# A change to a kernel

A Trainium2 kernel in raw Bass. Each change is traced through the code before it is run; then its result is given, and at the end why.

## The inputs

From the reference program:

~~~python
kernel_name = 'mk_conv_seq_d1_conv_nchw512_b19259'
_drawn_inputs = setup_inputs
def setup_inputs(seed: int = 0):
    np.random.seed(seed)
    _w = jnp.asarray
    def _rec_inputs():
        import jax
        import jax.numpy as jnp
        _gk = jax.random.key(seed)
        x = 7.22e-05 + 1 * jax.random.normal(jax.random.fold_in(_gk, 1), (16, 512, 32, 32), jnp.float32)
        return x
    x = _rec_inputs()
    def _L0_conv_setup():
        import jax, jax.numpy as jnp
        import numpy as np
        C = 512
        NUM_HEADS = 8
        HEAD_DIM = C // NUM_HEADS
        GROUPS = 32
        EPS = 1e-05
        def _group_norm(x, w, b):
            N, Cc, H, W = x.shape
            xg = x.reshape(N, GROUPS, Cc // GROUPS, H, W)
            mean = xg.mean(axis=(2, 3, 4), keepdims=True)
            var = xg.var(axis=(2, 3, 4), keepdims=True)
            xg = (xg - mean) * jax.lax.rsqrt(var + EPS)
            return xg.reshape(N, Cc, H, W) * w[None, :, None, None] + b[None, :, None, None]
        key = jax.random.key(seed)
        ks = jax.random.split(key, 7)
        N, H, W = (16, 32, 32)
        x = jax.random.normal(ks[0], (N, C, H, W), dtype=jnp.float32)
        norm_w = jax.random.normal(ks[1], (C,), dtype=jnp.float32) * 0.02 + 1.0
        norm_b = jax.random.normal(ks[2], (C,), dtype=jnp.float32) * 0.02
        qkv_w = jax.random.normal(ks[3], (3 * C, C), dtype=jnp.float32) * (1.0 / np.sqrt(C))
        qkv_b = jax.random.normal(ks[4], (3 * C,), dtype=jnp.float32) * 0.02
        proj_w = jax.random.normal(ks[5], (C, C), dtype=jnp.float32) * (1.0 / np.sqrt(C))
        proj_b = jax.random.normal(ks[6], (C,), dtype=jnp.float32) * 0.02
        return {'x': x, 'norm_w': norm_w, 'norm_b': norm_b, 'qkv_w': qkv_w, 'qkv_b': qkv_b, 'proj_w': proj_w, 'proj_b': proj_b}
    _L0_conv_all = _L0_conv_setup()
    _L0_conv_in = {k: v for k, v in _L0_conv_all.items() if k in ('norm_w', 'norm_b', 'qkv_w', 'qkv_b', 'proj_w', 'proj_b', )}
    del _L0_conv_all
    return {
        "x": x,
        "L0_conv_norm_w": _L0_conv_in["norm_w"],
        "L0_conv_norm_b": _L0_conv_in["norm_b"],
        "L0_conv_qkv_w": _L0_conv_in["qkv_w"],
        "L0_conv_qkv_b": _L0_conv_in["qkv_b"],
        "L0_conv_proj_w": _L0_conv_in["proj_w"],
        "L0_conv_proj_b": _L0_conv_in["proj_b"],
    }
def setup_inputs(seed=0):
    import zlib
    import numpy as np
    out = dict(_drawn_inputs(seed))
    spreads = {}
    factors = {'L0_conv_norm_w': 8.0,
     'L0_conv_qkv_b': 2.894,
     'L0_conv_proj_b': 21.776,
     'L0_conv_norm_b': 2.891}
    for name, (base, spread) in spreads.items():
        noise = np.random.default_rng([zlib.crc32(name.encode()), seed]).standard_normal(out[name].shape)
        drawn = base * np.exp(spread * noise) if base else spread * noise
        out[name] = jnp.asarray(drawn.astype(out[name].dtype))
    for name, factor in factors.items():
        out[name] = (out[name] * factor).astype(out[name].dtype)
    return out
~~~

## The kernel

This version passes the check below. Parts that the changes do not touch are left out, as marked.

~~~python
from contextlib import ExitStack
import concourse.bass as bass
from concourse import mybir
N_IMG, C, S = 16, 512, 1024
HEADS, D = 8, 64
P128 = 128
KT = C // P128
PAIRS = HEADS // 2
ST = S // P128
TILES = 2 * ST
GRP = 8
GW = 256
HALF = 512
# ... lines 14 to 31 stand in the diff
def qkv_at(q, has_next):
    j = found(QKV_SLOTS, q)
    return None if j is None or (j >= 18 and not has_next) else (j // CHUNKS + 1, j % CHUNKS)
# ... lines 35 to 41 stand in the diff
        if (j := qkv_at(q, has_next)) is not None and j[1] % 2 == 0:
            out.append(("qkv", j[0], j[1] // 2))
        if (c := proj_at(q, has_prev)) is not None and c % 2 == 0:
# ... lines 45 to 51 left out
def build(nc, x, wqkvT, bqkv, wpT, bp, gnw, gnb, ident_in, avg_in, out):
# ... lines 53 to 58 left out
    with ExitStack() as ctx:
        def sb(name, shape, dt=fp32):
            return ctx.enter_context(nc.sbuf_tensor(name, shape, dt))
        def sem(name):
            return ctx.enter_context(nc.semaphore(name))
# ... lines 64 to 66 left out
        Q = sb("Q", [P128, 2, 2, S], f32r)
        K = sb("K", [P128, 2, 2, 2, S], f32r)
        V = sb("V", [P128, 2, ST, 2, 2 * D], f32r)
# ... lines 70 to 72 left out
        a_hi = sb("a_hi", [P128, KT, S], f32r)
        a_lo = sb("a_lo", [P128, KT, S], f32r)
        x_t = sb("x_t", [P128, 2, S])
# ... lines 76 to 81 stand in the diff
        avg = sb("avg", [P128, P128])
        b_qkv = sb("b_qkv", [P128, 3 * PAIRS])
        b_p = sb("b_p", [P128, KT])
# ... lines 85 to 88 left out
        rcp = sb("rcp", [P128, TILES])
        rT = sb("rT", [TILES, P128])
        bn6 = sb("bn6", [P128, KT, 2, 6])
        gsum = sb("gsum", [P128, KT])
        gdev4 = sb("gdev4", [P128, KT, 4])
        gmean = sb("gmean", [P128, KT])
        gdev = sb("gdev", [P128, KT])
        gvar = sb("gvar", [P128, KT])
        grs = sb("grs", [P128, KT])
        m_half = sb("m_half", [P128, KT])
        gn_a = sb("gn_a", [P128, KT])
        gn_c = sb("gn_c", [P128, KT])
        ps_s = ctx.enter_context(nc.psum_tensor("ps_s", [P128, 2, S], fp32))
        ps_t = ctx.enter_context(nc.psum_tensor("ps_t", [P128, S], fp32))
        ps_o = ctx.enter_context(nc.psum_tensor("ps_o", [P128, HALF], fp32))
        ps_f = ctx.enter_context(nc.psum_tensor("ps_f", [P128, HALF], fp32))
        scores_done = sem("scores_done")
        ptrans_done = sem("ptrans_done")
        pv_done = sem("pv_done")
        qkv_done = sem("qkv_done")
        vtrans_done = sem("vtrans_done")
        proj_done = sem("proj_done")
        rtrans_done = sem("rtrans_done")
# ... lines 112 to 118 stand in the diff
        h_hi_done = sem("h_hi_done")
# ... lines 120 to 126 stand in the diff
        rcopy_done = sem("rcopy_done")
        stat_done = sem("stat_done")
        gn_read = sem("gn_read")
        gn_done = sem("gn_done")
        h32_done = sem("h32_done")
        res_done = sem("res_done")
        w_lo_done = sem("w_lo_done")
# ... lines 134 to 139 stand in the diff
        half_set = sem("half_set")
        const_in = sem("const_in")
        w_raw_in = [sem(f"w_raw_in{i}") for i in range(4)]
# ... lines 143 to 148 stand in the diff
        res_in = [sem(f"res_in{i}") for i in range(RES)]
        res_out = [sem(f"res_out{i}") for i in range(RES)]
        block = ctx.enter_context(nc.Block())
        def over_images(eng, body):
            body(0, False, True)
            with eng.Fori(1, LAST) as n:
                body(n, True, True)
            body(LAST, True, False)
# ... lines 157 to 163 stand in the diff
            else:
                eng.wait_ge(proj_done, (n - 1) * PROJ + 2 * (kind[1] + 1))
        @block.sync
        def _(sp):
            sp.dma_start(ident[:], ident_in).then_inc(const_in, 16)
            sp.dma_start(avg[:], avg_in).then_inc(const_in, 16)
            sp.dma_start(b_qkv[:], bqkv).then_inc(const_in, 16)
            sp.dma_start(b_p[:], bp).then_inc(const_in, 16)
            sp.dma_start(gn_w[:], gnw).then_inc(const_in, 16)
            sp.dma_start(gn_b[:], gnb).then_inc(const_in, 16)
            def load_x(m, use):
                k, s = use % KT, use % 2
                if use in (0, 1):
                    if not (isinstance(m, int) and m == 0):
                        sp.wait_ge(h_lo_done, KT * m - 1 + use)
                elif use < 6:
                    sp.wait_ge(stat_done, KT * m + use - 1)
                else:
                    sp.wait_ge(h_lo_done, KT * m + use - 5)
                sp.dma_start(x_t[:, s, :], x[m, k * P128:(k + 1) * P128, :]).then_inc(x_in[s], 16)
            def load_w_raw(b):
# ... lines 185 to 190 left out
                if b >= 4:
                    sp.wait_ge(w_lo_done, b - 3)
                dst = prob[:, (b % 4) // 2, (b % 2) * HALF:(b % 2 + 1) * HALF]
                sp.dma_start(dst.rearrange("p (k o) -> p k o", k=KT),
                             src.rearrange("(k p) o -> p k o", p=P128)).then_inc(w_raw_in[b % 4], 16)
            def store_w(b):
                sp.wait_ge(w_hi_done, b + 1)
                sp.wait_ge(w_lo_done, b + 1)
                sp.dma_start(w_scr[b], w_stage(b).bitcast(fp32)).then_inc(w_stored[b % WSTAGE], 16)
# ... lines 200 to 209 stand in the diff
                sp.wait_ge(r_out, (P + 1) * 16)
                if not (isinstance(P, int) and P == 0):
                    sp.wait_ge(mul_done, P)
                sp.dma_start(R[0:D, :], r_scr[par, 0:1, :].broadcast_to((D, S))).then_inc(r_in, 16)
                sp.dma_start(R[D:P128, :], r_scr[par, 1:2, :].broadcast_to((D, S))).then_inc(r_in, 16)
            def res_use(m, c):
                return c % RES, m * (PROJ // RES) + c // RES + 1
            def load_res(m, c):
                s, uses = res_use(m, c)
                if not (isinstance(m, int) and m == 0 and c < RES):
                    sp.wait_ge(res_out[s], (uses - 1) * 16)
                mt, half = c // 2, c % 2
                sp.dma_start(res[:, s, :], x[m, mt * P128:(mt + 1) * P128, half * HALF:(half + 1) * HALF]
                             ).then_inc(res_in[s], 16)
            def store_res(m, c):
                s, _ = res_use(m, c)
                mt, half = c // 2, c % 2
                sp.wait_ge(res_done, m * PROJ + c + 1)
# ... lines 228 to 240 left out
            load_x(0, 7)
            for s in range(WSTAGE):
                sp.wait_ge(w_stored[s], 16 * (3 * PAIRS + KT) // WSTAGE)
            for b in range(3):
# ... lines 245 to 252 stand in the diff
            def body(n, has_prev, has_next):
                blocks = block_list(has_prev, has_next)
                following = ([("qkv", 1, 0), ("qkv", 1, 1)] if has_next else [("proj", 0), ("proj", 1)])
                blocks_from = blocks + following
                def load_after(local):
# ... lines 258 to 263 left out
                    else:
                        slot = (16 * N_IMG - 4 + nxt - len(blocks)) % WRING
                    load_w(w_block(blocks_from[nxt]), slot)
# ... lines 267 to 283 stand in the diff
                            load_x(n + 1, k)
                        if (k := found(X_SLOTS, q)) is not None:
                            load_x(n + 1, KT + k)
            over_images(sp, body)
            spread_r(PAIRS * N_IMG - 1, 1)
            for c in range(RES):
                load_res(LAST, c)
            for m in range(WRING, KT):
                block_freed(sp, LAST + 1, ("proj", m - WRING))
                load_w(3 * PAIRS + m, (16 * N_IMG - 4 + m) % WRING)
            for c in range(PROJ):
                store_res(LAST, c)
                if c + RES < PROJ:
                    load_res(LAST, c + RES)
            for s in range(RES):
# ... lines 299 to 304 stand in the diff
                    pe.wait_ge(*fill_free[0])
                fill_free[0] = freed_by
            def three_passes(w, hi, lo, cols):
                steps = [(k, wh, mov) for k in range(KT) for wh, mov in ((0, hi), (0, lo), (1, hi))]
                for j, (k, wh, mov) in enumerate(steps):
                    last = nc.tensor.matmul(ps_f[:], w_ring[:, w, wh, k, :], mov[:, k, cols],
                                            start=(j == 0), stop=(j == len(steps) - 1))
                return last
            def qkv_chunk(P, c, ring, loads):
# ... lines 314 to 320 stand in the diff
                pe.wait_ge(h_lo_done, (m + 1) * KT)
            def proj_chunk(m, c, ring, loads):
                if c == 0:
                    pe.wait_ge(a_hi_done, (m + 1) * PAIRS)
                    pe.wait_ge(a_lo_done, (m + 1) * PAIRS)
                if c % 2 == 0:
                    pe.wait_ge(w_in[ring], loads * 16)
                half = c % 2
                take_fill_bank((res_done, m * PROJ + c + 1))
# ... lines 330 to 356 stand in the diff
                        last = nc.tensor.matmul(ps_s[:, i % 2, half * HALF:(half + 1) * HALF],
                                                Q[:, par, hd, t * P128:(t + 1) * P128],
                                                K[:, par, hd, hl, half * HALF:(half + 1) * HALF],
                                                start=(hl == 0), stop=(hl == 1))
                last.then_inc(scores_done, 1)
# ... lines 362 to 368 stand in the diff
                    for j, pt in enumerate((pt_hi, pt_lo)):
                        last = nc.tensor.matmul(ps_o[:, 0:GW], V[:, par, t, g // 4, :], pt[:, g % 2, t, :],
                                                start=(t == 0 and j == 0), stop=(t == ST - 1 and j == 1))
# ... lines 372 to 424 stand in the diff
        @block.scalar
        def _(act):
            def exp_tile(P, par, i):
                act.wait_ge(max_done, P * TILES + i + 1)
                if i == 0 and not (isinstance(P, int) and P < 2):
                    act.wait_ge(rcp_done, P - 1)
                nc.scalar.activation(prob[:, i % 2, :], ps_s[:, i % 2, :], ACT.Exp, bias=nmax[:, i % 2:i % 2 + 1],
                                     accum_out=rsum[:, par, i:i + 1]).then_inc(exp_done, 1)
            def pt_hi_tile(P, i):
                act.wait_ge(ptrans_done, P * TILES + i + 1)
                g = i // 2
                if i % 2 == 0 and (g >= 2 or not (isinstance(P, int) and P == 0)):
# ... lines 437 to 458 stand in the diff
                    nc.scalar.copy(o_tmp[0:D, :], ps_o[D:P128, 0:GW]).then_inc(o_copy_done, 1)
                else:
                    nc.scalar.copy(o_tmp[D:P128, :], ps_o[0:D, 0:GW]).then_inc(o_copy_done, 1)
            def a_hi_pair(P, p):
                act.wait_ge(mul_done, P + 1)
                if p == 0 and not (isinstance(P, int) and P == 0):
                    act.wait_ge(proj_done, P * 2)
                nc.scalar.copy(a_hi[:, p, :], U[:, p, :]).then_inc(a_hi_done, 1)
            def h_hi_tile(m, k):
                act.wait_ge(h32_done, m * KT + k + 1)
                if k == 0 and not (isinstance(m, int) and m == 0):
                    act.wait_ge(qkv_done, m * PAIRS * CHUNKS)
                nc.scalar.copy(h_hi[:, k, :], x_t[:, k % 2, :]).then_inc(h_hi_done, 1)
# ... lines 472 to 479 left out
                              SCALE if is_q else 1.0).then_inc(w_hi_done, 1)
            for k in range(KT):
# ... lines 482 to 489 stand in the diff
                    p, i = q // TILES, q % TILES
                    P = n * PAIRS + p
                    if i + 1 < TILES:
                        exp_tile(P, p % 2, i + 1)
# ... lines 494 to 508 stand in the diff
                        h_hi_tile(n + 1, k)
            over_images(act, body)
            last_pair = PAIRS * N_IMG - 1
            o_copy(last_pair, GRP - 1)
            a_hi_pair(last_pair, PAIRS - 1)
        @block.vector
        def _(dve):
            def as32(ap):
                return ap.bitcast(fp32)
            def max_tile(P, i):
                dve.wait_ge(scores_done, P * TILES + i + 1)
                nc.vector.tensor_reduce(nmax[:, i % 2:i % 2 + 1], ps_s[:, i % 2, :], AX, ALU.max,
                                        negate=True).then_inc(max_done, 1)
            def pt_lo_tile(P, i):
                dve.wait_ge(pt_hi_done, P * TILES + i + 1)
                g = i // 2
# ... lines 525 to 548 stand in the diff
                if g == 0 and not (isinstance(P, int) and P < PAIRS):
                    dve.wait_ge(a_lo_done, P - PAIRS + 1)
                own = slice(0, D) if g // 4 == 0 else slice(D, P128)
                nc.vector.tensor_tensor(U[own, p, (g % 4) * GW:(g % 4 + 1) * GW], ps_o[own, 0:GW], o_tmp[own, :],
                                        ALU.add).then_inc(o_add_done, 1)
            def recip(P, par):
                dve.wait_ge(exp_done, (P + 1) * TILES)
                if not (isinstance(P, int) and P == 0):
                    dve.wait_ge(rtrans_done, P)
                nc.vector.reciprocal(rcp[:], rsum[:, par, :]).then_inc(rcp_done, 1)
            def r_copy(P):
# ... lines 560 to 566 stand in the diff
                ins.then_inc(dve_step, 1)
                dve.wait_ge(dve_step, m * per + steps[0])
            GN_LINKS = 3 + 7
            def stats_tile(m, k):
                dve.wait_ge(x_in[k % 2], 16 * (m * KT + k // 2 + 1))
                for half in range(2):
                    ins = nc.vector.bn_stats(bn6[:, k, half, :], x_t[:, k % 2, half * HALF:(half + 1) * HALF])
                ins.then_inc(stat_done, 1)
            parts = bn6[:].rearrange("p k h (e f) -> p (k h e) f", f=3)
            means = parts[:, :, 1].rearrange("p (k e) -> p k e", e=4)
            def channel_means(m):
                dve.wait_ge(stat_done, (m + 1) * KT)
                nc.vector.tensor_reduce(gsum[:], means, AX, ALU.add).then_inc(gn_done, 1)
# ... lines 580 to 586 stand in the diff
                flat = gdev4[:].rearrange("p k e -> p (k e)")
                link(nc.vector.tensor_tensor(flat, flat, flat, ALU.mult), m, GN_LINKS)
                link(nc.vector.scalar_tensor_tensor(out=flat, in0=parts[:, :, 2], scalar=4.0 / S, in1=flat,
                                                    op0=ALU.mult, op1=ALU.add), m, GN_LINKS)
# ... lines 591 to 597 stand in the diff
                link(nc.vector.tensor_tensor(gvar[:], gvar[:], grs[:], ALU.mult), m, GN_LINKS)
                link(nc.vector.tensor_scalar(gvar[:], gvar[:], -0.5, 1.5, ALU.mult, ALU.add), m, GN_LINKS)
# ... lines 600 to 603 left out
            def h32_tile(m, k):
                dve.wait_ge(x_in[k % 2], 16 * (m * KT + 2 + k // 2 + 1))
                nc.vector.tensor_scalar(x_t[:, k % 2, :], x_t[:, k % 2, :], gn_a[:, k:k + 1], gn_c[:, k:k + 1],
                                        ALU.mult, ALU.add).then_inc(h32_done, 1)
            def proj_out(m, c):
                dve.wait_ge(proj_done, m * PROJ + c + 1)
                dve.wait_ge(res_in[c % RES], 16 * (m * (PROJ // RES) + c // RES + 1))
                nc.vector.scalar_tensor_tensor(out=res[:, c % RES, :], in0=ps_f[:], scalar=b_p[:, c // 2:c // 2 + 1],
                                               in1=res[:, c % RES, :], op0=ALU.add, op1=ALU.add).then_inc(res_done, 1)
            dve.wait_ge(const_in, 96)
            for p in range(PAIRS):
                last = nc.vector.tensor_scalar(b_qkv[:, 3 * p:3 * p + 1], b_qkv[:, 3 * p:3 * p + 1], SCALE, None, ALU.mult)
            last.then_inc(bias_done, 1)
            def w_lo(b):
                dve.wait_ge(w_hi_done, b + 1)
                src = prob[:, (b % 4) // 2, (b % 2) * HALF:(b % 2 + 1) * HALF]
                hi, lo = w_stage(b)[:, 0:HALF], w_stage(b)[:, HALF:]
                is_q = b < 3 * PAIRS and b % 3 == 0
                nc.vector.scalar_tensor_tensor(out=lo, in0=src, scalar=SCALE if is_q else 1.0, in1=as32(hi),
                                               op0=ALU.mult, op1=ALU.subtract).then_inc(w_lo_done, 1)
            for b in range(3 * PAIRS + KT):
# ... lines 625 to 627 left out
                if b == 10:
                    channel_means(0)
                    deviations(0)
                    group_variance(0)
# ... lines 632 to 684 stand in the diff
        def _(pool):
            def h_lo_tile(m, k):
# ... lines 687 to 723 stand in the diff
def kernel(x, L0_conv_norm_w, L0_conv_norm_b, L0_conv_qkv_w, L0_conv_qkv_b, L0_conv_proj_w, L0_conv_proj_b):
    import numpy as np
# ... lines 726 to 747 left out
~~~

## The check

Each version is built for the chip and then run in the instruction-level simulator with its race detector on. The run must end, and the outputs must be finite and agree with the reference within bounds. A version can fail by a data race, a semaphore race, a deadlock, NaN or inf, wrong values, a read of memory that it has not written, or a refusal by the build. The simulator fills memory that was never written with NaN and refuses most reads of bytes that still belong to an earlier tile. The race detector takes semaphore waits and drains, with what follows from them, as order. Queue order serves between TensorE's matmuls and transposes, except in the row-tile case below; on another engine it does not order a compute instruction's write after an earlier compute instruction's read, whatever the distance. It also counts as data races, when nothing orders them, two engines on one PSUM bank and 32-partition quadrant, reads included; two matmuls from different row tiles of one tiling mode into one bank and quadrant; and two Pool instructions in which different Q7 cores both read or both write the same 16 partitions, the cores being counted from each operand's start partition. A wait on an engine's compute instruction covers its earlier compute instructions. Most reads of SBUF or PSUM bytes last written under another tensor's name are refused, padding included.

## Change 1, to the kernel above

~~~diff
--- before.py
+++ after.py
@@ -14,18 +14,20 @@
 EPS = 1e-5
 SCALE = D ** -0.5
 CHUNKS = 6
+COLUMN = (1, 2, 0)
+PIECES = 4
 PROJ = 2 * KT
-RES = 4
+RES = 2
 WRING = 2
 WSTAGE = 8
 LAST = N_IMG - 1
-QKV_SLOTS = [16 * p + i for p in range(3) for i in (1, 3, 5, 7, 9, 11)] + [48 + i for i in (5, 6, 8, 9, 11, 13)]
-VT_SLOTS = [14, 30, 46, 63]
+QKV_SLOTS = [16 * p + i for p in range(3) for i in (1, 3, 5, 7, 9, 11)] + [48 + i for i in (5, 6, 7, 8, 10, 12)]
+VT_SLOTS = [16 * p + i for p in range(4) for i in (8, 10, 12, 14)]
 PROJ_SLOTS = [13, 15, 29, 31, 45, 47, 49, 51]
-STAT_SLOTS = [16, 18, 20, 22]
-GN_MEAN_SLOT, GN_VAR_SLOT = 24, 26
+STAT_SLOTS = [7, 9, 11, 13]
+GN_MEAN_SLOT, GN_VAR_SLOT = 18, 20
 NORM_SLOTS = [44, 46, 49, 51]
-A_HI_SLOTS = [6, 53, 55, 57]
+A_HI_SLOTS = [8, 53, 55, 57]
 X_SLOTS = [33, 34, 47, 50]
 def found(slots, q):
     return slots.index(q) if q in slots else None
@@ -35,7 +37,8 @@
 def proj_at(q, has_prev):
     return found(PROJ_SLOTS, q) if has_prev else None
 def vt_at(q, has_next):
-    return q in VT_SLOTS and (q != VT_SLOTS[-1] or has_next)
+    j = found(VT_SLOTS, q)
+    return None if j is None or (j >= 12 and not has_next) else (j // PIECES + 1, j % PIECES)
 def block_list(has_prev, has_next):
     out = []
     for q in range(PAIRS * TILES):
@@ -76,6 +79,7 @@
         U = sb("U", [P128, PAIRS, S])
         R = sb("R", [P128, S])
         v32 = sb("v32", [P128, S])
+        kq32 = sb("kq32", [P128, 2, HALF])
         o_tmp = sb("o_tmp", [P128, GW])
         res = sb("res", [P128, RES, HALF])
         ident = sb("ident", [P128, P128])
@@ -112,7 +116,7 @@
         gavg_done = sem("gavg_done")
         exp_done = sem("exp_done")
         pt_hi_done = sem("pt_hi_done")
-        qkv_hi_done = sem("qkv_hi_done")
+        qkv32_done = sem("qkv32_done")
         v_hi_done = sem("v_hi_done")
         o_copy_done = sem("o_copy_done")
         a_hi_done = sem("a_hi_done")
@@ -120,7 +124,6 @@
         w_hi_done = sem("w_hi_done")
         max_done = sem("max_done")
         pt_lo_done = sem("pt_lo_done")
-        qk_lo_done = sem("qk_lo_done")
         v_lo_done = sem("v_lo_done")
         o_add_done = sem("o_add_done")
         rcp_done = sem("rcp_done")
@@ -134,6 +137,8 @@
         bias_done = sem("bias_done")
         dve_step = sem("dve_step")
         root_done = sem("root_done")
+        kq_hi_done = sem("kq_hi_done")
+        split_done = sem("split_done")
         mul_done = sem("mul_done")
         a_lo_done = sem("a_lo_done")
         h_lo_done = sem("h_lo_done")
@@ -143,6 +148,7 @@
         w_stored = [sem(f"w_stored{i}") for i in range(WSTAGE)]
         w_in = [sem(f"w_in{i}") for i in range(WRING)]
         k_copied = sem("k_copied")
+        q_moved = [sem(f"q_moved{i}") for i in range(2)]
         x_in = [sem(f"x_in{i}") for i in range(2)]
         r_out = sem("r_out")
         r_in = sem("r_in")
@@ -157,7 +163,7 @@
         def w_stage(b):
             return (a_hi, a_lo)[b // 4 % 2][:, b % 4, :]
         def w_block(kind):
-            return 3 * (kind[1] % PAIRS) + kind[2] if kind[0] == "qkv" else 3 * PAIRS + kind[1]
+            return 3 * (kind[1] % PAIRS) + COLUMN[kind[2]] if kind[0] == "qkv" else 3 * PAIRS + kind[1]
         def block_freed(eng, n, kind):
             if kind[0] == "qkv":
                 eng.wait_ge(qkv_done, (n * PAIRS + kind[1]) * CHUNKS + 2 * (kind[2] + 1))
@@ -200,10 +206,15 @@
             def load_w(b, slot):
                 sp.dma_start(w_ring[:, slot].rearrange("p a k o -> p (a k o)").bitcast(fp32), w_scr[b]).then_inc(w_in[slot], 16)
             def copy_k(P, par, half):
-                sp.wait_ge(qk_lo_done, P * 4 + 3 + half)
+                sp.wait_ge(split_done, P * 4 + 1 + half)
                 cols = slice(half * HALF, (half + 1) * HALF)
                 sp.dma_start(K[D:P128, par, 0, :, cols].bitcast(fp32), K[0:D, par, 0, :, cols].bitcast(fp32)).then_inc(k_copied, 16)
                 sp.dma_start(K[0:D, par, 1, :, cols].bitcast(fp32), K[D:P128, par, 1, :, cols].bitcast(fp32)).then_inc(k_copied, 16)
+            def move_q(P, par, half):
+                sp.wait_ge(split_done, P * 4 + 3 + half)
+                cols = slice(half * HALF, (half + 1) * HALF)
+                sp.dma_start(Q[D:P128, par, 0, cols].bitcast(fp32), kq32[0:D, half, :]).then_inc(q_moved[half], 16)
+                sp.dma_start(Q[0:D, par, 1, cols].bitcast(fp32), kq32[D:P128, half, :]).then_inc(q_moved[half], 16)
             def spread_r(P, par):
                 sp.wait_ge(rcopy_done, P + 1)
                 sp.dma_start(r_scr[par].rearrange("h (t s) -> (h t) s", s=P128), rT[:]).then_inc(r_out, 16)
@@ -245,8 +256,10 @@
                 if b >= WRING:
                     block_freed(sp, 0, ("qkv", 0, b - WRING))
                 load_w(b, b % WRING)
-            copy_k(0, 0, 0)
-            copy_k(0, 0, 1)
+            for half in range(2):
+                copy_k(0, 0, half)
+            for half in range(2):
+                move_q(0, 0, half)
             for t in range(WRING):
                 block_freed(sp, 0, ("qkv", 0, 3 - WRING + t))
                 load_w(w_block(("qkv", 1, t)), (3 + t) % WRING)
@@ -267,17 +280,20 @@
                 for q in range(PAIRS * TILES):
                     p, i = q // TILES, q % TILES
                     P = n * PAIRS + p
-                    if i == 1 and (p > 0 or has_prev):
+                    if i == 2 and (p > 0 or has_prev):
                         spread_r(P - 1, (p - 1) % 2)
                     if (j := qkv_at(q - 1, has_next)) is not None and j[1] % 2 == 1:
                         load_after(blocks.index(("qkv", j[0], j[1] // 2)))
                     if (c := proj_at(q - 1, has_prev)) is not None and c % 2 == 1:
                         load_after(blocks.index(("proj", c // 2)))
-                    if (j := qkv_at(q - 2, has_next)) is not None and j[1] in (2, 3):
-                        copy_k(n * PAIRS + j[0], j[0] % 2, j[1] - 2)
+                    if (j := qkv_at(q - 2, has_next)) is not None:
+                        if j[1] < 2:
+                            copy_k(n * PAIRS + j[0], j[0] % 2, j[1])
+                        elif j[1] >= 4:
+                            move_q(n * PAIRS + j[0], j[0] % 2, j[1] - 4)
                     if (c := proj_at(q - 2, has_prev)) is not None:
                         store_res(n - 1, c)
-                    if (c := proj_at(q + 3, has_prev)) is not None:
+                    if (c := proj_at(q + 1, has_prev)) is not None:
                         load_res(n - 1, c)
                     if has_next:
                         if (k := found(STAT_SLOTS, q + 1)) is not None:
@@ -299,6 +315,7 @@
                 sp.wait_ge(res_out[s], 16 * N_IMG * PROJ // RES)
         @block.tensor
         def _(pe):
+            o_free = [None]
             fill_free = [None]
             def take_fill_bank(freed_by):
                 if fill_free[0] is not None:
@@ -314,7 +331,7 @@
                 if c % 2 == 0:
                     pe.wait_ge(w_in[ring], loads * 16)
                 half = c % 2
-                take_fill_bank((qk_lo_done, P * 4 + c + 1) if c < 4 else (qkv_hi_done, P * CHUNKS + c + 1))
+                take_fill_bank((qkv32_done, P * CHUNKS + c + 1))
                 three_passes(ring, h_hi, h_lo, slice(half * HALF, (half + 1) * HALF)).then_inc(qkv_done, 1)
             def h_ready(m):
                 pe.wait_ge(h_hi_done, (m + 1) * KT)
@@ -330,27 +347,27 @@
                 three_passes(ring, a_hi, a_lo, slice(half * HALF, (half + 1) * HALF)).then_inc(proj_done, 1)
             def group_average(m, step):
                 pe.wait_ge(gn_done, 2 * m + 1 + step)
-                take_fill_bank((gn_read, 2 * m + 1 + step))
-                nc.tensor.matmul(ps_f[:, 0:KT], avg[:], gsum[:], start=True, stop=True).then_inc(gavg_done, 1)
-            def transpose_v(P, tiles_before):
-                pe.wait_ge(qkv_hi_done, (P + 1) * CHUNKS)
-                if tiles_before is not None:
-                    pe.wait_ge(pt_lo_done, tiles_before)
-                for t in range(ST):
-                    last = nc.tensor.transpose(ps_t[:, t * P128:(t + 1) * P128], v32[:, t * P128:(t + 1) * P128], ident[:])
+                o_free[0] = (gn_read, 2 * m + 1 + step)
+                nc.tensor.matmul(ps_o[:, GW:GW + KT], avg[:], gsum[:], start=True, stop=True).then_inc(gavg_done, 1)
+            def transpose_v(P, piece):
+                pe.wait_ge(qkv32_done, P * CHUNKS + 3 + piece // 2)
+                o_free[0] = (v_lo_done, P * PIECES + piece + 1)
+                for j in range(2):
+                    t = 2 * piece + j
+                    last = nc.tensor.transpose(ps_o[:, GW + j * P128:GW + (j + 1) * P128], v32[:, t * P128:(t + 1) * P128], ident[:])
                 last.then_inc(vtrans_done, 1)
-            def transpose_p(P, i, v_before):
-                if v_before is not None:
-                    pe.wait_ge(v_lo_done, v_before)
-                elif i > 0 or not (isinstance(P, int) and P == 0):
+            def transpose_p(P, i):
+                if i > 0 or not (isinstance(P, int) and P == 0):
                     pe.wait_ge(pt_lo_done, P * TILES + i)
                 for t in range(ST):
                     last = nc.tensor.transpose(ps_t[:, t * P128:(t + 1) * P128], prob[:, i % 2, t * P128:(t + 1) * P128], ident[:])
                 last.then_inc(ptrans_done, 1)
             def scores(P, par, i):
                 if i == 0:
-                    pe.wait_ge(qk_lo_done, (P + 1) * 4)
                     pe.wait_ge(k_copied, (P + 1) * 64)
+                    pe.wait_ge(q_moved[0], (P + 1) * 32)
+                if i == ST // 2:
+                    pe.wait_ge(q_moved[1], (P + 1) * 32)
                 hd, t = i // ST, i % ST
                 for half in range(2):
                     for hl in range(2):
@@ -362,7 +379,10 @@
             def pv_group(P, par, g):
                 pe.wait_ge(pt_lo_done, P * TILES + 2 * g + 2)
                 if g == 0:
-                    pe.wait_ge(v_lo_done, P + 1)
+                    pe.wait_ge(v_lo_done, (P + 1) * PIECES)
+                if o_free[0] is not None:
+                    pe.wait_ge(*o_free[0])
+                    o_free[0] = None
                 if g > 0 or not (isinstance(P, int) and P == 0):
                     pe.wait_ge(o_add_done, P * GRP + g)
                 for t in range(ST):
@@ -372,53 +392,54 @@
                 last.then_inc(pv_done, 1)
             def transpose_r(P):
                 pe.wait_ge(rcp_done, P + 1)
-                take_fill_bank((rcopy_done, P + 1))
-                nc.tensor.transpose(ps_f[0:TILES, 0:P128], rcp[:], ident[:]).then_inc(rtrans_done, 1)
+                o_free[0] = (rcopy_done, P + 1)
+                nc.tensor.transpose(ps_o[0:TILES, GW:GW + P128], rcp[:], ident[:]).then_inc(rtrans_done, 1)
             pe.wait_ge(const_in, 96)
             group_average(0, 0)
+            pe.wait_ge(gn_read, 1)
             group_average(0, 1)
+            pe.wait_ge(gn_read, 2)
             h_ready(0)
             for c in range(CHUNKS):
                 qkv_chunk(0, c, c // 2 % WRING, c // 2 // WRING + 1)
-            transpose_v(0, None)
+            for piece in range(PIECES):
+                if piece > 0:
+                    pe.wait_ge(v_lo_done, piece)
+                transpose_v(0, piece)
             scores(0, 0, 0)
             scores(0, 0, 1)
             def body(n, has_prev, has_next):
-                fill_free[0] = (qkv_hi_done, (n * PAIRS + 1) * CHUNKS)
+                fill_free[0] = (qkv32_done, (n * PAIRS + 1) * CHUNKS)
+                o_free[0] = (v_lo_done, (n * PAIRS + 1) * PIECES)
                 blocks = block_list(has_prev, has_next)
                 for q in range(PAIRS * TILES):
                     p, i = q // TILES, q % TILES
                     P = n * PAIRS + p
-                    v_before = None
-                    if q == 0:
-                        v_before = P + 1
-                    elif vt_at(q - 1, has_next):
-                        v_before = n * PAIRS + VT_SLOTS.index(q - 1) + 2
                     pe.wait_ge(exp_done, P * TILES + i + 1)
                     if i + 2 < TILES:
                         scores(P, p % 2, i + 2)
                     elif p < PAIRS - 1 or has_next:
                         scores(P + 1, (p + 1) % 2, i + 2 - TILES)
-                    transpose_p(P, i, v_before)
+                    transpose_p(P, i)
+                    if i == 0 and (p > 0 or has_prev):
+                        pv_group(P - 1, (p - 1) % 2, GRP - 1)
+                        transpose_r(P - 1)
+                    if i > 0 and i % 2 == 0:
+                        pv_group(P, p % 2, i // 2 - 1)
                     if has_next and q in (GN_MEAN_SLOT, GN_VAR_SLOT):
                         group_average(n + 1, (GN_MEAN_SLOT, GN_VAR_SLOT).index(q))
-                    if i == 0 and (p > 0 or has_prev):
-                        transpose_r(P - 1)
-                        pv_group(P - 1, (p - 1) % 2, GRP - 1)
-                    if i > 0 and i % 2 == 0:
-                        pv_group(P, p % 2, i // 2 - 1)
+                    if (j := vt_at(q, has_next)) is not None:
+                        transpose_v(n * PAIRS + j[0], j[1])
                     if (j := qkv_at(q, has_next)) is not None:
                         if j == (PAIRS, 0):
                             h_ready(n + 1)
                         qkv_chunk(n * PAIRS + j[0], j[1], *block_use(n, blocks.index(("qkv", j[0], j[1] // 2))))
                     if (c := proj_at(q, has_prev)) is not None:
                         proj_chunk(n - 1, c, *block_use(n, blocks.index(("proj", c // 2))))
-                    if vt_at(q, has_next):
-                        transpose_v(n * PAIRS + VT_SLOTS.index(q) + 1, P * TILES + i + 1)
             over_images(pe, body)
             last_pair = PAIRS * N_IMG - 1
+            pv_group(last_pair, (PAIRS - 1) % 2, GRP - 1)
             transpose_r(last_pair)
-            pv_group(last_pair, (PAIRS - 1) % 2, GRP - 1)
             for c in range(PROJ):
                 u = 16 * N_IMG - 4 + c // 2
                 proj_chunk(LAST, c, u % WRING, u // WRING + 1)
@@ -437,22 +458,21 @@
                     act.wait_ge(pv_done, P * GRP + g - 1)
                 nc.scalar.copy(pt_hi[:, g % 2, :, (i % 2) * P128:(i % 2 + 1) * P128],
                                ps_t[:].rearrange("p (t s) -> p t s", s=P128)).then_inc(pt_hi_done, 1)
-            def qkv_hi(P, par, p, c):
+            def qkv32(P, p, c):
                 t, half = c // 2, c % 2
                 cols = slice(half * HALF, (half + 1) * HALF)
+                b = 3 * p + COLUMN[t]
                 act.wait_ge(qkv_done, P * CHUNKS + c + 1)
-                b = 3 * p + t
+                if t == 0 and not (isinstance(P, int) and P == 0):
+                    act.wait_ge(q_moved[half], P * 32)
                 if t == 2:
-                    nc.scalar.activation(v32[:, cols], ps_f[:], ACT.Identity, bias=b_qkv[:, b:b + 1]).then_inc(qkv_hi_done, 1)
-                    return
-                A = Q[0:D, par, 0, cols] if t == 0 else K[0:D, par, 0, 0, cols]
-                B = Q[D:P128, par, 1, cols] if t == 0 else K[D:P128, par, 1, 0, cols]
-                nc.scalar.activation(A, ps_f[0:D, :], ACT.Identity, bias=b_qkv[0:D, b:b + 1])
-                nc.scalar.activation(B, ps_f[D:P128, :], ACT.Identity, bias=b_qkv[D:P128, b:b + 1]).then_inc(qkv_hi_done, 1)
-            def v_hi(P, par):
-                act.wait_ge(vtrans_done, P + 1)
-                dst = V[:, par].rearrange("p t h c -> p (t h) c")[:, :, 0:D]
-                nc.scalar.copy(dst, ps_t[:].rearrange("p (a c) -> p a c", c=D)).then_inc(v_hi_done, 1)
+                    act.wait_ge(split_done, P * 4 + 1 + half)
+                nc.scalar.activation(v32[:, cols] if t == 1 else kq32[:, half, :], ps_f[:], ACT.Identity,
+                                     bias=b_qkv[:, b:b + 1]).then_inc(qkv32_done, 1)
+            def v_hi(P, par, piece):
+                act.wait_ge(vtrans_done, P * PIECES + piece + 1)
+                dst = V[:, par, 2 * piece:2 * piece + 2].rearrange("p t h c -> p (t h) c")[:, :, 0:D]
+                nc.scalar.copy(dst, ps_o[:, GW:2 * GW].rearrange("p (a c) -> p a c", c=D)).then_inc(v_hi_done, 1)
             def o_copy(P, g):
                 act.wait_ge(pv_done, P * GRP + g + 1)
                 if g // 4 == 0:
@@ -482,8 +502,9 @@
                 h_hi_tile(0, k)
             act.wait_ge(bias_done, 1)
             for c in range(CHUNKS):
-                qkv_hi(0, 0, 0, c)
-            v_hi(0, 0)
+                qkv32(0, 0, c)
+            for piece in range(PIECES):
+                v_hi(0, 0, piece)
             exp_tile(0, 0, 0)
             def body(n, has_prev, has_next):
                 for q in range(PAIRS * TILES):
@@ -494,15 +515,14 @@
                     elif p < PAIRS - 1 or has_next:
                         exp_tile(P + 1, (p + 1) % 2, i + 1 - TILES)
                     pt_hi_tile(P, i)
-                    if vt_at(q, has_next):
-                        o = VT_SLOTS.index(q) + 1
-                        v_hi(n * PAIRS + o, o % 2)
                     if i == 1 and (p > 0 or has_prev):
                         o_copy(P - 1, GRP - 1)
                     if i >= 3 and i % 2 == 1:
                         o_copy(P, (i - 3) // 2)
+                    if (j := vt_at(q - 1, has_next)) is not None:
+                        v_hi(n * PAIRS + j[0], j[0] % 2, j[1])
                     if (j := qkv_at(q - 1, has_next)) is not None:
-                        qkv_hi(n * PAIRS + j[0], j[0] % 2, j[0] % PAIRS, j[1])
+                        qkv32(n * PAIRS + j[0], j[0] % PAIRS, j[1])
                     if (k := found(A_HI_SLOTS, q)) is not None and (k > 0 or has_prev):
                         a_hi_pair(n * PAIRS + k - 1, (k - 1) % PAIRS)
                     if has_next and (k := found(NORM_SLOTS, q - 1)) is not None:
@@ -525,24 +545,10 @@
                 cols = slice((i % 2) * P128, (i % 2 + 1) * P128)
                 nc.vector.tensor_tensor(pt_lo[:, g % 2, :, cols], ps_t[:].rearrange("p (t s) -> p t s", s=P128),
                                         as32(pt_hi[:, g % 2, :, cols]), ALU.subtract).then_inc(pt_lo_done, 1)
-            def qk_lo(P, par, p, c):
-                t, half = c // 2, c % 2
-                cols = slice(half * HALF, (half + 1) * HALF)
-                b = 3 * p + t
-                dve.wait_ge(qkv_hi_done, P * CHUNKS + c + 1)
-                low, up = slice(0, D), slice(D, P128)
-                for hd, own, other in ((0, low, up), (1, up, low)):
-                    if t == 0:
-                        dst, hi = Q[other, par, hd, cols], Q[own, par, hd, cols]
-                    else:
-                        dst, hi = K[own, par, hd, 1, cols], K[own, par, hd, 0, cols]
-                    last = nc.vector.scalar_tensor_tensor(out=dst, in0=ps_f[own, :], scalar=b_qkv[own, b:b + 1],
-                                                          in1=as32(hi), op0=ALU.add, op1=ALU.subtract)
-                last.then_inc(qk_lo_done, 1)
-            def v_lo(P, par):
-                dve.wait_ge(v_hi_done, P + 1)
-                both = V[:, par].rearrange("p t h c -> p (t h) c")
-                nc.vector.tensor_tensor(both[:, :, D:2 * D], ps_t[:].rearrange("p (a c) -> p a c", c=D),
+            def v_lo(P, par, piece):
+                dve.wait_ge(v_hi_done, P * PIECES + piece + 1)
+                both = V[:, par, 2 * piece:2 * piece + 2].rearrange("p t h c -> p (t h) c")
+                nc.vector.tensor_tensor(both[:, :, D:2 * D], ps_o[:, GW:2 * GW].rearrange("p (a c) -> p a c", c=D),
                                         as32(both[:, :, 0:D]), ALU.subtract).then_inc(v_lo_done, 1)
             def o_add(P, p, g):
                 dve.wait_ge(o_copy_done, P * GRP + g + 1)
@@ -560,7 +566,7 @@
                 dve.wait_ge(rtrans_done, P + 1)
                 if not (isinstance(P, int) and P == 0):
                     dve.wait_ge(r_out, P * 16)
-                nc.vector.tensor_copy(rT[:], ps_f[0:TILES, 0:P128]).then_inc(rcopy_done, 1)
+                nc.vector.tensor_copy(rT[:], ps_o[0:TILES, GW:GW + P128]).then_inc(rcopy_done, 1)
             steps = [0]
             def link(ins, m, per=24):
                 steps[0] += 1
@@ -580,7 +586,7 @@
             def deviations(m):
                 dve.wait_ge(gavg_done, 2 * m + 1)
                 steps[0] = 0
-                nc.vector.tensor_scalar(gmean[:], ps_f[:, 0:KT], 0.25, None, ALU.mult).then_inc(gn_read, 1)
+                nc.vector.tensor_scalar(gmean[:], ps_o[:, GW:GW + KT], 0.25, None, ALU.mult).then_inc(gn_read, 1)
                 dve.wait_ge(gn_read, 2 * m + 1)
                 every = gmean[:].rearrange("p (k o) -> p k o", o=1).broadcast_to((P128, KT, 4))
                 link(nc.vector.tensor_tensor(gdev4[:], means, every, ALU.subtract), m, GN_LINKS)
@@ -591,7 +597,7 @@
                 nc.vector.tensor_reduce(gsum[:], gdev4[:], AX, ALU.add).then_inc(gn_done, 1)
             def group_variance(m):
                 dve.wait_ge(gavg_done, 2 * m + 2)
-                nc.vector.tensor_scalar(gvar[:], ps_f[:, 0:KT], 0.25, EPS, ALU.mult, ALU.add).then_inc(gn_read, 1)
+                nc.vector.tensor_scalar(gvar[:], ps_o[:, GW:GW + KT], 0.25, EPS, ALU.mult, ALU.add).then_inc(gn_read, 1)
             def coefficients(m):
                 dve.wait_ge(root_done, m + 1)
                 link(nc.vector.tensor_tensor(gvar[:], gvar[:], grs[:], ALU.mult), m, GN_LINKS)
@@ -632,53 +638,50 @@
                     coefficients(0)
             for k in range(KT):
                 h32_tile(0, k)
-            dve.wait_ge(bias_done, 1)
-            for c in range(4):
-                qk_lo(0, 0, 0, c)
-            v_lo(0, 0)
+            for piece in range(PIECES):
+                v_lo(0, 0, piece)
             max_tile(0, 0)
             max_tile(0, 1)
             def body(n, has_prev, has_next):
                 for q in range(PAIRS * TILES):
                     p, i = q // TILES, q % TILES
                     P = n * PAIRS + p
+                    if i == TILES - 1:
+                        recip(P, p % 2)
                     if i + 2 < TILES:
                         max_tile(P, i + 2)
                     elif p < PAIRS - 1 or has_next:
                         max_tile(P + 1, i + 2 - TILES)
                     pt_lo_tile(P, i)
-                    if vt_at(q, has_next):
-                        o = VT_SLOTS.index(q) + 1
-                        v_lo(n * PAIRS + o, o % 2)
+                    j = vt_at(q - 1, has_next)
+                    if j is not None:
+                        dve.wait_ge(v_hi_done, (n * PAIRS + j[0]) * PIECES + j[1] + 1)
                     if i == 1 and (p > 0 or has_prev):
                         o_add(P - 1, (p - 1) % PAIRS, GRP - 1)
+                        r_copy(P - 1)
                     if i >= 3 and i % 2 == 1:
                         o_add(P, p, (i - 3) // 2)
-                    if (j := qkv_at(q - 1, has_next)) is not None and j[1] < 4:
-                        qk_lo(n * PAIRS + j[0], j[0] % 2, j[0] % PAIRS, j[1])
+                    if j is not None:
+                        v_lo(n * PAIRS + j[0], j[0] % 2, j[1])
                     if (c := proj_at(q - 1, has_prev)) is not None:
                         proj_out(n - 1, c)
-                    if i == 0 and (p > 0 or has_prev):
-                        r_copy(P - 1)
-                    if i == TILES - 1:
-                        recip(P, p % 2)
                     if has_next:
                         if (k := found(STAT_SLOTS, q)) is not None:
                             stats_tile(n + 1, k)
                             if k == KT - 1:
                                 channel_means(n + 1)
-                        if q == GN_MEAN_SLOT:
+                        if q == GN_MEAN_SLOT + 1:
                             deviations(n + 1)
-                        if q == GN_VAR_SLOT:
+                        if q == GN_VAR_SLOT + 1:
                             group_variance(n + 1)
-                        if q == GN_VAR_SLOT + 1:
+                        if q == GN_VAR_SLOT + 2:
                             coefficients(n + 1)
                         if (k := found(NORM_SLOTS, q)) is not None:
                             h32_tile(n + 1, k)
             over_images(dve, body)
             last_pair = PAIRS * N_IMG - 1
+            o_add(last_pair, PAIRS - 1, GRP - 1)
             r_copy(last_pair)
-            o_add(last_pair, PAIRS - 1, GRP - 1)
             for c in range(PROJ):
                 proj_out(LAST, c)
         @block.gpsimd
@@ -687,37 +690,57 @@
                 pool.wait_ge(h_hi_done, m * KT + k + 1)
                 nc.gpsimd.tensor_tensor(h_lo[:, k, :], x_t[:, k % 2, :], h_hi[:, k, :].bitcast(fp32),
                                         ALU.subtract).then_inc(h_lo_done, 1)
+                pool.wait_ge(h_lo_done, m * KT + k + 1)
+            def split_kq(P, par, c):
+                t, half = c // 2, c % 2
+                cols = slice(half * HALF, (half + 1) * HALF)
+                pool.wait_ge(qkv32_done, P * CHUNKS + c + 1)
+                rows = (slice(0, D), slice(D, P128))
+                hi = [Q[rows[hd], par, hd, cols] if t == 2 else K[rows[hd], par, hd, 0, cols] for hd in range(2)]
+                for hd in range(2):
+                    ins = nc.gpsimd.tensor_copy(hi[hd], kq32[rows[hd], half, :])
+                ins.then_inc(kq_hi_done, 1)
+                pool.wait_ge(kq_hi_done, P * 4 + (c if c < 2 else c - 2) + 1)
+                for hd in range(2):
+                    lo = kq32[rows[hd], half, :] if t == 2 else K[rows[hd], par, hd, 1, cols]
+                    ins = nc.gpsimd.tensor_tensor(lo, kq32[rows[hd], half, :], hi[hd].bitcast(fp32), ALU.subtract)
+                ins.then_inc(split_done, 1)
+                pool.wait_ge(split_done, P * 4 + (c if c < 2 else c - 2) + 1)
             def divide_pair(P, p):
                 pool.wait_ge(r_in, (P + 1) * 32)
                 pool.wait_ge(o_add_done, (P + 1) * GRP)
                 nc.gpsimd.tensor_tensor(U[:, p, :], U[:, p, :], R[:], ALU.mult).then_inc(mul_done, 1)
+                pool.wait_ge(mul_done, P + 1)
             def a_lo_pair(P, p):
                 pool.wait_ge(a_hi_done, P + 1)
                 nc.gpsimd.tensor_tensor(a_lo[:, p, :], U[:, p, :], a_hi[:, p, :].bitcast(fp32),
                                         ALU.subtract).then_inc(a_lo_done, 1)
+                pool.wait_ge(a_lo_done, P + 1)
             def root(m):
                 pool.wait_ge(gn_read, 2 * m + 2)
                 nc.gpsimd.tensor_tensor(grs[:], gvar[:], m_half[:], ALU.pow).then_inc(root_done, 1)
+                pool.wait_ge(root_done, m + 1)
             nc.gpsimd.memset(m_half[:], -0.5).then_inc(half_set, 1)
             pool.wait_ge(half_set, 1)
             root(0)
             for k in range(KT):
                 h_lo_tile(0, k)
+            for c in (0, 1, 4, 5):
+                split_kq(0, 0, c)
             def body(n, has_prev, has_next):
-                P = n * PAIRS
-                if has_prev:
-                    divide_pair(P - 1, PAIRS - 1)
-                    a_lo_pair(P - 1, PAIRS - 1)
-                divide_pair(P, 0)
-                if has_next:
-                    root(n + 1)
-                divide_pair(P + 1, 1)
-                if has_next:
-                    for k in range(KT):
+                for q in range(PAIRS * TILES):
+                    p, i = q // TILES, q % TILES
+                    P = n * PAIRS + p
+                    if has_next and (k := found(NORM_SLOTS, q - 1)) is not None:
                         h_lo_tile(n + 1, k)
-                divide_pair(P + 2, 2)
-                for p in range(PAIRS - 1):
-                    a_lo_pair(P + p, p)
+                    if (j := qkv_at(q - 1, has_next)) is not None and j[1] not in (2, 3):
+                        split_kq(n * PAIRS + j[0], j[0] % 2, j[1])
+                    if i == 4 and (p > 0 or has_prev):
+                        divide_pair(P - 1, (p - 1) % PAIRS)
+                    if (k := found(A_HI_SLOTS, q)) is not None and (k > 0 or has_prev):
+                        a_lo_pair(n * PAIRS + k - 1, (k - 1) % PAIRS)
+                    if has_next and q == GN_VAR_SLOT + 1:
+                        root(n + 1)
             over_images(pool, body)
             divide_pair(PAIRS * N_IMG - 1, PAIRS - 1)
             a_lo_pair(PAIRS * N_IMG - 1, PAIRS - 1)
~~~

### Trace

1. Hunks in order.
 - Constants: `COLUMN`, `PIECES`, `RES = 2`, new slot lists.
 - `vt_at` returns (pair, piece).
 - New buffer `kq32`; semaphores `qkv32_done`, `kq_hi_done`, `split_done`, `q_moved` replace `qkv_hi_done`, `qk_lo_done`.
 - `w_block` goes through `COLUMN`.
 - SP: `copy_k` waits on `split_done`, new `move_q`, prologue calls, `spread_r` at i=2, `load_res` one slot ahead.
 - PE: `o_free`; group averages, V transposes and the rcp transpose leave `ps_f`/`ps_t` for `ps_o[:, GW:]`; `pv_group` now precedes `transpose_r`, in loop and tail.
 - ACT: `qkv32`; `v_hi` by piece.
 - DVE: `qk_lo` gone, `v_lo` by piece, `recip` earlier, `r_copy` after `o_add`, GN reads from `ps_o`.
 - Pool: `split_kq`, self-waits, slot-driven body.

2. `COLUMN = (1, 2, 0)`: chunks 0,1 are K, 2,3 V, 4,5 Q. In the loop, `w_block(("qkv", 1, 0))` = 3+1 = 4, the K block of pair 1, and the bias is `b = 3 * p + COLUMN[t]`. These agree. Is pair 0 of image 0 fetched in that order too? SP's prologue is `for b in range(3):` with the unchanged `load_w(b, b % WRING)`, and `load_w` reads `w_scr[b]`. Slot 0 therefore gets block 0. `is_q = b < 3 * PAIRS and b % 3 == 0` names block 0 as Q. PE runs `qkv_chunk(0, c, c // 2 % WRING, ...)`, so chunks 0,1 multiply by Q weights and ACT stores the result as K with K's bias. Chunks 2,3 (V) use K weights; chunks 4,5 (Q) use V weights. Image 0, heads 0 and 1 come out finite and wrong. With norm weights scaled by 8 the attention output is large, so the error is well over rounding. This is a value fault, seen only at the final comparison.

3. `kq32` reuse. K chunks of pair P wait `q_moved[half] >= P*32`; Q chunks wait `split_done >= P*4+1+half`. Pool's K half finishes as split P*4+1+half, and Q half as P*4+3+half, which `move_q` awaits. Per half, two DMAs give 32 per pair, and both must land before the next write. No mixed increment can satisfy the wait early, because the next `move_q` on that half follows a split that depends on it.

4. Pool operands are SBUF only, with matching row slices. A row-64 operand is handled by cores counted from partition 64, unlike full-width operations; each added `pool.wait_ge(...)` after a Pool operation orders these. The two copies in `split_kq` touch disjoint partitions, and `kq_hi_done` comes before the subtract.

5. Scores. i=0 waits `k_copied` (P+1)*64 and `q_moved[0]`; i=4 waits `q_moved[1]` for columns 512 up. At the end of an image, Q chunk 4 is slot 58: ACT and Pool act at 59, SP moves at 60, and scores(P+1,0) issue at q=62. Chunk 5 is slot 60, moved at 62, needed at i=4 of scores, issued at the following image's q=2. No cycle appears.

6. Group norm. Stats at 7..13, `channel_means` at 13, average at 18, `deviations` at 19, average at 20, variance and `root` at 21, coefficients at 22. Pool's q=20 `divide_pair` needs `spread_r` at q=18, which needs `r_copy` at q=17. It flows. Norm tiles at 44..51 precede `h_ready` at slot 53. Residuals with `RES` 2: the load for c=6 at q=48 follows the store of c=4 at q=47, so the slot is free.

7. `ps_o` is [128, 512] fp32, one 2 KiB bank. The Trainium skill's PSUM page says that two engines on one bank and quadrant collide even at disjoint columns. Does ACT read PV columns while PE is still writing the upper half? Take q=8: PE does `pv_group(P,3)`, signals `pv_done`, then `transpose_v`. ACT's `o_copy(P,3)` at q=9 waits only on `pv_done`, but just before it `pt_hi_tile(P, 9)` waits `ptrans_done` of q=9, a PE instruction after that `transpose_v`. That wait covers the earlier write.

8. Other readers at q=9: DVE waits `v_hi_done` before `o_add`, so ACT's `o_copy` and `v_hi` are over before DVE reads. PE's next `pv_group` waits `o_free` (`v_lo_done`) and `o_add_done`. For q=18 and 20, DVE's `o_add`, which awaits `o_copy`, precedes `deviations` and `group_variance`. In the prologue the explicit `gn_read` and `v_lo_done` waits serialise users.

9. The rcp transpose inside the loop: at i=0 PE does `pv_group(P-1,7)` then `transpose_r(P-1)`. ACT reads at i=1 after `pt_hi_tile(P,1)`, whose `ptrans_done` wait lies after that transpose on PE. DVE does `o_add`, then `r_copy`; at i=2 PE waits `rcopy_done` through `o_free`. Ordered.

10. The tail has no following `pt_hi_tile`. PE: `pv_group(last_pair, ..., GRP - 1)` then `transpose_r(last_pair)`. ACT after the loop: `o_copy(last_pair, GRP - 1)`, whose wait is `pv_done >= P*GRP + 8`, satisfied by the PV matmul alone. For g=7 it takes the branch reading `ps_o[0:D, 0:GW]`, partitions 0 to 63, quadrants 0 and 1. `transpose_r` writes `ps_o[0:TILES, GW:GW + P128]`, partitions 0 to 15, quadrant 0, same bank.

11. Does anything order these two? `transpose_r` waits only `rcp_done >= P+1`, given by DVE's `recip` at i=15, before PV group 7 even matters; nothing from ACT's `o_copy_done` precedes it. ACT's last PE wait, `ptrans_done` for tile 63, is earlier than both PE instructions. DVE's `r_copy` comes after `o_add`, but that orders only DVE. So the read and the write are unordered both ways. DVE's `o_add` reads rows 64 to 127, quadrants 2 and 3, and escapes the conflict.

12. Remaining places: `recip` before `max_tile` at i=15 needs exp 15, issued by ACT at i=14 from max 15 of i=13, so no cycle. `a_hi` slot 8 follows `divide_pair` at 4 and precedes projection slot 13. V's other parity was last read by PV group 7 at i=0, before V piece 0 at i=8.

13. Weighing. Two faults stand: the prologue's unpermuted weight blocks, certain to give wrong values at the comparison, and the tail's unordered PE write against ACT read in one bank and quadrant, met during the simulated run on any order-based detector. The race should be reported before outputs are compared, so a data race is forecast, with wrong values as the runner-up.

Verdict before the run: it fails with a data race (chance of passing: 3 in 100).

### Result

The version failed with a data race.

~~~text
PsumBankConflict: PSUM bank conflict (core 0): Activation READ(ps_o) and the earlier PE WRITE(ps_o) both use PSUM bank 6, partitions 0-31, and nothing orders them: the earlier instruction is PE instruction #27136 and engine Activation is only synchronized with PE instructions through #27135.
Prior Instruction I-7103 :  PE Matmult wait:S[rcp_done]>=64 out=[dt.float32@ps_o_set+256:[[512, 16], [1, 128]]] in=[dt.float32@ident_set:[[128, 128], [1, 128]], dt.float32@rcp_set:[[16, 128], [1, 16]]] start_tensor_calc=True stop_tensor_calc=True is_transpose=True tile_size=(128, 32) tile_position=(0, 0)  update:S[rtrans_done]++1
Current Instruction I-9018 : ACT TensorCopy wait:S[pv_done]>=512 out=[dt.float32@o_tmp_set+16384:[[256, 64], [1, 256]]] in=[dt.float32@ps_o_set:[[512, 64], [1, 256]]]  update:S[o_copy_done]++1
~~~

## Trying a fix

Steps 10 and 11 found this: #27136 is the tail's `transpose_r` (`rcp_done>=64`), I-9018 is `o_copy(last_pair, GRP - 1)` (`pv_done>=512`), bank 6, partitions 0-31. The transpose needs a wait on `o_copy_done`. Step 2's unpermuted prologue loads are mended too.

~~~diff
--- before.py
+++ after.py
@@ -256,5 +256,5 @@
                 if b >= WRING:
                     block_freed(sp, 0, ("qkv", 0, b - WRING))
-                load_w(b, b % WRING)
+                load_w(w_block(("qkv", 0, b)), b % WRING)
             for half in range(2):
                 copy_k(0, 0, half)
@@ -440,4 +440,5 @@
             last_pair = PAIRS * N_IMG - 1
             pv_group(last_pair, (PAIRS - 1) % 2, GRP - 1)
+            pe.wait_ge(o_copy_done, (last_pair + 1) * GRP)
             transpose_r(last_pair)
             for c in range(PROJ):
~~~

`o_copy_done` reaches 64 * 8 = 512 only when the last copy has read `ps_o`, so the transpose follows it. The copy needs just the PV group already issued, so no cycle arises. The prologue now fetches blocks 1, 2, 0, matching K, V, Q chunks and their biases; ring slots and load counts stay the same. A further value fault, hidden until now because the run stopped before the comparison, is the main remaining risk. Chance of passing: 88 in 100.

The patched version deadlocked.

~~~text
DeadlockException: Deadlock detected!
simulate(): machine quiescent with 30 timeline(s) still parked — deadlock:
  core 0 I-10813: parked on SemWait { wait: SyncWait { sync_type: semaphore, id: 159, ant_name: Some("res_in0"), wait_mode: sem_ge_imm, wait_value: Some(992), wait_reg: None }, receive_overhead_ns: 7 }
  core 0 I-10815: parked on DeviceAcquire { device: Engine { engine: DVE, component: WAIT_STAGE }, role: OTHER, parts: DeviceParts { mask: 65535, mode: 0 } }
  core 0 I-11435: parked on SemWait { wait: SyncWait { sync_type: semaphore, id: 97, ant_name: Some("barrier_Pool_Activation_PE_DVE_SP_release"), wait_mode: sem_ge_imm, wait_value: Some(1), wait_reg: None }, receive_overhead_ns: 4 }
[cut]
~~~

### A second try, on top of the first

The reported race is gone, and a fault that it hid now shows; nothing patched causes it. The message, which is cut, parks DVE on `res_in0` at 992 = 16 * 62. In `proj_out`, with `RES = 2`, that is 15 * 4 + c // 2 + 1, so c = 2 of `LAST`. SP's tail loads residuals 0 and 1, then the loop over `range(WRING, KT)` waits for blocks 0 and 1 before any store. Block 1 needs projection chunk 3, whose `take_fill_bank` needs `proj_out` of chunk 2. That needs residual 2, loaded only later by the same SP: a cycle. `RES = 4` had loaded residual 2 beforehand. A repair must let residuals 2 and 3 come before the wait for block 1. Moving the weight loads into the store loop keeps `RES = 2` and its SBUF saving.

~~~diff
--- before.py
+++ after.py
@@ -305,11 +305,12 @@
             for c in range(RES):
                 load_res(LAST, c)
-            for m in range(WRING, KT):
-                block_freed(sp, LAST + 1, ("proj", m - WRING))
-                load_w(3 * PAIRS + m, (16 * N_IMG - 4 + m) % WRING)
             for c in range(PROJ):
                 store_res(LAST, c)
                 if c + RES < PROJ:
                     load_res(LAST, c + RES)
+                m = WRING + c // 2
+                if c % 2 == 1 and m < KT:
+                    block_freed(sp, LAST + 1, ("proj", m - WRING))
+                    load_w(3 * PAIRS + m, (16 * N_IMG - 4 + m) % WRING)
             for s in range(RES):
                 sp.wait_ge(res_out[s], 16 * N_IMG * PROJ // RES)
~~~

After store 1 SP loads residual 3, then weight block 2, whose wait on chunk 1 already holds; chunks 2 and 3 use blocks on chip. After store 3 it loads block 3, ahead of chunk 6. Every wait then points backwards, and load counts and ring slots are unchanged. The residual slots are reused only after their stores. The comparison of values has still not been reached, so a wrong value remains the chief risk. Chance of passing: 91 in 100.

The patched version passed the check.

The run confirms the patch: no race or deadlock, and the values agree; it was not run on a chip. It cures both reported faults. The second try asked for more than the rule does: the wait for block 1 needs chunk 3, and so only residual 2 before it; residual 3 serves `proj_out` of chunk 3, which that wait does not need. The prologue hunk was never tested alone, but step 2's reasoning supports it. Given up: PE's tail transpose no longer overlaps ACT's last copy, and the load of weight block 2 now also stands behind store 1 and the load of residual 3. The change's layout and `RES = 2` stay.

## Why change 1 failed

The deciding rule, in the check's text and the Trainium skill's PSUM page, goes by bank and quadrant, not by column. Before the change the transpose wrote `ps_f`, another bank. Inside the loop, `pt_hi_tile(P, 1)` waits on a PE instruction issued after `transpose_r`; the tail has no such wait.

The second fault's rule: SP issues in program order, so a wait must not stand before a load on which its own increment depends. Before the change, four preloaded residuals carried the tail past chunk 3.

A run on the chip could go wrong too: the skill reports a collision error and wrong data when such accesses overlap. Overlap in this kernel is not run.

The trace in hindsight. Steps 10 and 11 decided the first failure, naming the exact pair.

Step 11, "ACT's last PE wait, `ptrans_done` for tile 63": false. At i=15 `o_copy(P, 6)` follows, waiting `pv_done` >= 63*8+7 = 511; the finding survives.

Step 13, "Two faults stand": three do. The tail deadlock of the second run was missed. Step 6 tested `RES` 2 against the loop's slots and did not walk SP's tail.

Step 2's weight order fault is right from the code, though no run showed it alone; the patched version loads through `w_block`.

Step 13 rightly expected the race to be reported before any comparison of outputs.

To carry over. When a transpose moves into the spare columns of a PSUM bank that another engine reads, check the ordering in the tail separately, where the loop's later waits are absent. When a buffer ring shrinks, walk the tail's preloads against each wait that stands before the next load.
